# A change to a kernel

A Trainium2 kernel in raw Bass. Each change is traced through the code before it is run; then its result is given, and at the end why.

## The inputs

The reference program's inputs, by name, type and shape:

~~~text
L0_attn_x: float32 [2, 1024, 128]
L0_attn_Wq: float32 [128, 128]
L0_attn_bq: float32 [128]
L0_attn_Wk: float32 [128, 128]
L0_attn_bk: float32 [128]
L0_attn_Wv: float32 [128, 128]
L0_attn_bv: float32 [128]
L0_ffn_router_w: float32 [8, 128]
L0_ffn_w1: float32 [8, 128, 512]
L0_ffn_b1: float32 [8, 512]
L0_ffn_w2: float32 [8, 512, 128]
L0_ffn_b2: float32 [8, 128]
L0_c: float32 [2, 128]
L0_wmod: float32 [128, 768]
L1_attn_Wq: float32 [128, 1024]
L1_attn_Wk: float32 [128, 1024]
L1_attn_Wv: float32 [128, 1024]
L1_attn_Wo: float32 [1024, 128]
L1_attn_rel_emb: float32 [32, 16]
L1_ffn_wi: float32 [512, 128]
L1_ffn_bi: float32 [512]
L1_ffn_wo: float32 [128, 512]
L1_ffn_bo: float32 [128]
L1_ffn_lora_A: float32 [8, 16, 128]
L1_ffn_lora_B: float32 [8, 512, 16]
L1_ffn_gate_w: float32 [8, 128]
L1_ffn_gate_b: float32 [8]
L1_c: float32 [2, 128]
L1_wmod: float32 [128, 768]
~~~

## The kernel

This version passes the check below. Parts that the changes do not touch are left out, as marked.

~~~python
from contextlib import ExitStack
import numpy as np
import concourse.bass as bass
from concourse import mybir
F32 = mybir.dt.float32
F32R = mybir.dt.float32r
BF16 = mybir.dt.bfloat16
U32 = mybir.dt.uint32
ALU = mybir.AluOpType
ACT = mybir.ActivationFunctionType
AX = mybir.AxisListType
P = 128
B, S, D = 2, 1024, 128
TB = S // P
NT = B * TB
E = 8
F = 512
FC = F // P
N = B * S
CAP = -(-3 * N // (2 * E))
CT = CAP // P
H, DK = 16, 64
PAIRS = H // 2
R = 16
BUCKETS = 32
EPS = 1e-5
QK_SCALE = float(D) ** -0.5
NEG = -3.0e38
VEC = 2048
STRIP = S + (TB - 1) * P
CK = 512
STEPS = 4 * TB
UNIT = 2 * TB
ROWS = 64
def rel_one_hot():
    hot = np.zeros((BUCKETS, VEC), np.float32)
    for col in range(VEC - 1):
        rel = col - (S - 1)
        n = abs(rel)
        if n < 8:
            bucket = n
        else:
            bucket = min(8 + (n * n // 64).bit_length() - 1, 15)
        hot[bucket + (16 if rel > 0 else 0), col] = 1.0
    return hot
def build(nc, rel_hot, L0_attn_x, L0_attn_Wq, L0_attn_bq, L0_attn_Wk, L0_attn_bk, L0_attn_Wv, L0_attn_bv,
# ... lines 47 to 50 left out
    with ExitStack() as ctx:
        ctx.enter_context(nc.allow_non_contiguous_dma(reason="small weight rearrangements"))
        def sb(name, shape, dt=F32):
            return ctx.enter_context(nc.sbuf_tensor(name, shape, dt))
        def ps(name, cols):
            return ctx.enter_context(nc.psum_tensor(name, [P, cols], F32))
        def sem(name):
            return ctx.enter_context(nc.semaphore(name))
        slots_in = nc.dram_tensor("slots_in", (E * CAP + N, D), F32, kind="Internal").ap()
        slots_out = nc.dram_tensor("slots_out", (E * CAP, D), F32, kind="Internal").ap()
        x_saved = nc.dram_tensor("x_saved", (N, D), F32, kind="Internal").ap().rearrange("(t p) d -> p t d", p=P)
        bias_vec = nc.dram_tensor("bias_vec", (H, VEC), F32, kind="Internal")
        with nc.sbuf_tensor("x", [P, NT, D], F32) as x:
            pass
        h_high = sb("h_high", [P, N], F32R)
        with nc.sbuf_tensor("arena", [P, PAIRS * N], F32) as arena:
# ... lines 67 to 72 left out
        mod = sb("mod", [P, 2, B, 4, D])
# ... lines 74 to 79 left out
        QS = sb("QS", [P, 2, 2, S], F32R)
        KS = sb("KS", [P, 2, 2, 2, S], F32R)
# ... lines 82 to 93 left out
        ctxT = arena[:, :].rearrange("p (a n) -> p a n", a=PAIRS)
        def part(region, at, n):
            return region[:, at:at + n]
        w1 = part(arena, 0, E * F).rearrange("p (e f) -> p e f", e=E)
        w2 = part(arena, 4096, E * F).rearrange("p (e c d) -> p e c d", e=E, c=FC)
        slotT = part(arena, 8192, E * CAP)
        slot_rows = part(arena, 11264, E * CAP).rearrange("p (t d) -> p t d", t=E * CT)
        wmod = [part(arena, 14336, 768), part(arena, 15104, 768)]
        siluT = part(arena, 15872, 4)
        before = part(arena, 15876, 64).bitcast(BF16)
# ... lines 104 to 142 left out
        rel_sb = arena[32:32 + BUCKETS, 8192 + VEC:8192 + VEC + H]
        zero_rows = part(arena, 11264, E * CAP)
        SC = [ps("SC0", 2 * 512), ps("SC1", 2 * 512)]
        PT = [ps("PTA", 512), ps("PTB", 512)]
        CX = ps("CX", 512)
        MI = ps("MI", 512)
        CX0 = [CX[:, 0:P], MI[:, 0:P]]
        four = [PT[0][:, :], PT[1][:, :], CX[:, :], MI[:, :]]
        four_sc = [SC[0][:, 0:512], SC[0][:, 512:1024], SC[1][:, 0:512], SC[1][:, 512:1024]]
        sems = {}
        def ev(name):
            if name not in sems:
                sems[name] = ctx.enter_context(nc.semaphore("s_" + name))
            return sems[name]
        C_B1, C_BQ, C_BK, C_BI, C_C, C_RW, C_GW, NROWS = 0, 32, 33, 34, 38, 42, 50, 58
        WI, LA, WO, LB = 0, 4, 5, 9
        def bc_rows(ap, n):
            return ap.unsqueeze(2).to_broadcast([ap.shape[0], ap.shape[1], n])
        def bc_tiles(ap, n):
            return ap.unsqueeze(1).to_broadcast([ap.shape[0], n, ap.shape[1]])
        def tiles(b):
            return slice(b * TB, (b + 1) * TB)
        fills0 = [(kind, b, half) for b in range(B) for kind in "qkv" for half in range(2)]
        def out_of(f):
            mine = [g for g in range(f + 1) if (fills0[g][0] == "v") == (fills0[f][0] == "v")]
            return ("v0_out" if fills0[f][0] == "v" else "qk0_out"), len(mine)
        def load_strips(sp, copy, p):
            sp.dma_start(strips[:, copy, :, :],
                         bass.AP(bias_vec, p * (2 * VEC), [[1, P], [VEC, 2], [1, STRIP]])).then_inc(ev("strips%d" % copy), 16)
        def load_weights(sp, p):
            for n, w in enumerate((L1_attn_Wq, L1_attn_Wk, L1_attn_Wv)):
                sp.dma_start(wpair[:, n, :], w[:, bass.ts(p, P)]).then_inc(ev("ld_pair"), 16)
        def stack_half(sp, u, half):
            b, n = (u % 2, u) if isinstance(u, int) else (u[1], 2 * u[0] + u[1])
            for k in range(2):
                sp.wait_ge(ev("low_out"), 4 * n + 2 * half + k + 1)
                at = slice(half * 512, half * 512 + 512)
                for hd in range(2):
                    mine = slice(hd * DK, hd * DK + DK)
                    for side in range(2):
                        rows_ = slice(side * DK, side * DK + DK)
                        if k == 0:
                            sp.dma_start(QS[rows_, b, hd, at].bitcast(F32),
                                         stage_of(u, half)[mine, side, :].bitcast(F32)).then_inc(ev("stacked_q"), 16)
                        else:
                            sp.dma_start(KS[rows_, b, hd, :, at].bitcast(F32),
                                         stage_of(u, half)[mine, 2:4, :].bitcast(F32)).then_inc(ev("stacked_k"), 16)
        def pair_dma(sp, p, last=False):
            sp.wait_ge(ev("scores"), STEPS * p)
            for half in range(2):
# ... lines 193 to 204 left out
        def chunk_bank(u, c):
            return four[c % 4] if isinstance(u, int) else MI[:, :]
        def stage_of(u, q):
            return stage1 if isinstance(u, int) and q == 1 else stage[:, :, :]
        def has_chunk(i, last):
            return i < STEPS and i % 2 == 0 and i % UNIT < 12 and not (last and i >= UNIT)
        def act_chunk(act, u, c):
            b, n = (u % 2, u) if isinstance(u, int) else (u[1], 2 * u[0] + u[1])
            kind, q = chunks[c]
            act.wait_ge(ev("proj_full"), 6 * n + c + 1)
            if kind == "v":
                act.copy(V1[:, b, 4 * q:4 * q + 4, :].rearrange("p t d -> p (t d)"), chunk_bank(u, c)).then_inc(ev("high_out"), 1)
                return
            k = 0 if kind == "q" else 2
            if not isinstance(u, int):
                act.wait_ge(ev("stacked_" + kind), 64 * (2 * n + q))
            act.mul(stage_of(u, q)[:, k, :], chunk_bank(u, c), -1.0 if kind == "q" else 1.0).then_inc(ev("high_out"), 1)
        def act_step(act, p, i, first=False, last=False):
            n = STEPS * p + i
            G = STEPS // 2
# ... lines 225 to 243 left out
            if has_chunk(i, last):
                act_chunk(act, (p + i // UNIT, (i // UNIT + 1) % 2), i % UNIT // 2)
        def pair_act(act, p, first=False, last=False):
            for i in range(STEPS):
                act_step(act, p, i, first, last)
        def dve_chunk(dve, u, c):
            n = u if isinstance(u, int) else 2 * u[0] + u[1]
            kind, q = chunks[c]
            if kind == "v":
                return
            k = 0 if kind == "q" else 2
            dve.wait_ge(ev("high_out"), 6 * n + c + 1)
            dve.scalar_tensor_tensor(out=stage_of(u, q)[:, k + 1, :], in0=chunk_bank(u, c), scalar=-1.0 if kind == "q" else 1.0,
                                     in1=stage_of(u, q)[:, k, :].bitcast(F32), op0=ALU.mult, op1=ALU.subtract).then_inc(ev("low_out"), 1)
        def dve_step(dve, p, i, first=False, last=False):
            n = STEPS * p + i
            if i % 2 == 0 and not (first and i < 6):
# ... lines 261 to 265 left out
                dve.tensor_tensor(arena[:, bass.ds(pair * N + gg * P, P)],
                                  bass.AP(CX, P - 1, [[512, P], [-1, P]]),
                                  bass.AP(Rsb, (g % 2) * P + P - 1, [[2 * P, P], [-1, P]]), ALU.mult).then_inc(ev("ctx_out"), 1)
            if i < STEPS:
                b, qt, hd = i // UNIT, (i % UNIT) // 2, i % 2
                dve.wait_ge(ev("scores"), n + 1)
                if i % UNIT == 0:
                    dve.wait_ge(ev("strips%d" % b), 16 * (p + 1) if isinstance(p, int) else p * 16 + 16)
                at = (TB - 1 - qt) * P
                dve.sem_inc(ev("minimum_started"), 1)
# ... lines 276 to 286 left out
            if i % 2 == 0 and not (first and i < 2) and i < STEPS + 2:
# ... lines 288 to 293 left out
                dve.tensor_copy(rwide[:, j // 2, :, :], rinv[:, j:j + 2].unsqueeze(2).to_broadcast([P, 2, DK])).then_inc(ev("rinv_done"), 1)
        def pair_dve(dve, p, first=False, last=False):
            for i in range(STEPS):
                dve_step(dve, p, i, first, last)
        def pe_chunk(pe, u, c):
            b, n = (u % 2, u) if isinstance(u, int) else (u[1], 2 * u[0] + u[1])
            kind, q = chunks[c]
            if c == 0 and b == 0:
                pe.wait_ge(ev("w_split"), (u[0] if not isinstance(u, int) else 0) + 1)
            bank = chunk_bank(u, c)
            if isinstance(u, int):
                if c >= 4:
                    pe.wait_ge(ev("low_out"), c - 3)
            elif c >= 1 and chunks[c - 1][0] != "v":
                pe.wait_ge(ev("low_out"), 4 * n + c)
            else:
                pe.wait_ge(ev("high_out"), 6 * n + c)
            at = b * S + q * CK
            if kind == "v":
                for t in range(4):
                    ins = pe.matmul(bank[:, t * P:(t + 1) * P], hT[:, at + t * P:at + (t + 1) * P], wpair[:, 2, :],
                                    start=True, stop=True)
            else:
                for n, (hp, wp) in enumerate(((0, 0), (1, 0), (0, 1))):
                    rhs = h_parts[hp][:, at:at + CK]
                    if kind == "q":
                        rhs = bass.AP(h_parts[hp], at + P - 1, [[N, P], [P, CK // P], [-1, P]])
                    ins = pe.matmul(bank, wsplit[:, wp, "qk".index(kind), :], rhs, start=(n == 0), stop=(n == 2))
            ins.then_inc(ev("proj_full"), 1)
        def pe_step(pe, p, i, first=False, last=False):
            n = STEPS * p + i
            G = STEPS // 2
            if i < STEPS:
                b, qt, hd = i // UNIT, (i % UNIT) // 2, i % 2
                if i % UNIT == 0:
                    pe.wait_ge(ev("stacked_q"), p * 256 + 128 * (b + 1))
                    pe.wait_ge(ev("stacked_k"), p * 256 + 128 * (b + 1))
                if not (first and i < 2):
                    pe.wait_ge(ev("exp_done"), n - 1)
                lhs = QS[:, b, hd, qt * P:(qt + 1) * P]
                for k in range(2):
                    for part_ in range(2):
                        ins = pe.matmul(SC[hd][:, k * 512:(k + 1) * 512], lhs, KS[:, b, hd, part_, k * 512:(k + 1) * 512],
                                        start=(part_ == 0), stop=(part_ == 1))
                ins.then_inc(ev("scores"), 1)
            if not (first and i < 2) and i < STEPS + 2:
                j = (i - 2) % STEPS
                pe.wait_ge(ev("exp_done"), n - 1)
                for half in range(2):
                    if not (first and i < 3):
                        pe.wait_ge(ev("ptA_out" if half == 0 else "ptB_out"), n - 2)
                    for t in range(4):
                        ins = pe.transpose(PT[half][:, t * P:(t + 1) * P],
                                           probs[:, j % 2, (4 * half + t) * P:(4 * half + t + 1) * P], ident[:, :])
                    ins.then_inc(ev("ptA_full" if half == 0 else "ptB_full"), 1)
            if has_chunk(i, last):
                if not (first and i < 4):
                    pe.wait_ge(ev("r_out"), G * p + i // 2 - 1)
                pe_chunk(pe, (p + i // UNIT, (i // UNIT + 1) % 2), i % UNIT // 2)
            if not (first and i < 4):
                g, half = i // 2 - 2, i % 2
                gg = g % G
                vb = gg // TB
                pe.wait_ge(ev("ptA_out" if half == 0 else "ptB_out"), STEPS * p + 2 * g + 2)
                if half == 0 and not (first and g < 1):
                    pe.wait_ge(ev("ctx_out"), G * p + g)
                for t in range(4 * half, 4 * half + 4):
# ... lines 361 to 366 left out
            if i % 2 == 1 and not (first and i < 3) and i < STEPS + 3:
# ... lines 368 to 377 left out
                pe.transpose(MI[:, 0:P], rwide[:, g % 2, :, :].rearrange("p h d -> p (h d)"),
                             ident[:, :]).then_inc(ev("r_full"), 1)
        def pair_pe(pe, p, first=False, last=False):
            for i in range(STEPS):
                pe_step(pe, p, i, first, last)
        block = ctx.enter_context(nc.Block())
        @block.sync
        def _(sp):
# ... lines 386 to 390 left out
            sp.dma_start(rows[C_C + 2:C_C + 4, :], L1_c).then_inc(ev("ld_rows"), 16)
            sp.dma_start(rows[C_RW:C_RW + E, :], L0_ffn_router_w).then_inc(ev("ld_rows"), 16)
            sp.dma_start(rows[C_GW:C_GW + E, :], L1_ffn_gate_w).then_inc(ev("ld_rows"), 16)
            for b in range(B):
# ... lines 395 to 401 left out
            sp.dma_start(wmod[1], L1_wmod).then_inc(ev("ld_wmod1"), 16)
            sp.dma_start(w1, L0_ffn_w1.rearrange("e d f -> d e f")).then_inc(ev("ld_w1"), 16)
            sp.dma_start(w2, L0_ffn_w2.rearrange("e (c f) d -> f e c d", c=FC)).then_inc(ev("ld_w2"), 16)
            sp.dma_start(b2b, L0_ffn_b2.unsqueeze(0).to_broadcast([P, E, D])).then_inc(ev("ld_b2"), 16)
            sp.wait_ge(ev("zeros"), 1)
            sp.dma_start(slots_in[0:E * CAP, :].rearrange("(p r) d -> p (r d)", p=P), zero_rows).then_inc(ev("slots_zeroed"), 16)
            sp.wait_ge(ev("vec_ready"), 4)
            sp.dma_start(bias_vec.ap(), vec_sb).then_inc(ev("vec_stored"), 16)
            sp.wait_ge(ev("vec_stored"), 16)
            load_weights(sp, 0)
            sp.wait_ge(ev("pv0"), NT)
            sp.wait_ge(ev("scores0"), NT)
            load_strips(sp, 0, 0)
            load_strips(sp, 1, 0)
            sp.wait_ge(ev("scattered"), 16 * NT)
            sp.dma_start(slot_rows, slots_in[0:E * CAP, :].rearrange("(t p) d -> p t d", p=P)).then_inc(ev("slots_loaded"), 16)
            for e in range(E):
                sp.wait_ge(ev("expert_out"), e + 1)
                sp.dma_start(slots_out[e * CAP:(e + 1) * CAP, :].rearrange("(t p) d -> p t d", p=P),
                             slot_rows[:, e * CT:(e + 1) * CT, :]).then_inc(ev("slots_stored"), 16)
            for b in range(B):
                sp.wait_ge(ev("x_quarter"), 2 * b + 2)
                sp.dma_start(x_saved[:, tiles(b), :], x[:, tiles(b), :]).then_inc(ev("x_saved%d" % b), 16)
            for half in range(2):
                stack_half(sp, 0, half)
            pair_dma(sp, 0)
            with sp.Fori(1, PAIRS - 1) as p:
                pair_dma(sp, p)
            pair_dma(sp, PAIRS - 1, last=True)
            sp.wait_ge(ev("proj_full"), 12 * PAIRS)
            sp.dma_start(x[:, :, :], x_saved).then_inc(ev("x_back"), 16)
# ... lines 433 to 452 left out
            def link(ins):
                steps[0] += 1
                ins.then_inc(ev("pool_step"), 1)
                pool.wait_ge(ev("pool_step"), steps[0])
# ... lines 457 to 518 left out
        def _(act):
# ... lines 520 to 524 left out
            act.copy(w0T.rearrange("p w d -> p (w d)"), SC[0][:, 0:384]).then_inc(ev("w0T_ready"), 1)
            def norm_roots(n, batches=(0, 1)):
                for b in batches:
                    act.wait_ge(ev("var_ready"), 2 * n + b + 1)
                    act.activation(st[:, 3, tiles(b)], st[:, 2, tiles(b)], ACT.Sqrt).then_inc(ev("root_ready"), 1)
            def norm_out(n, batches=(0, 1)):
                layer, m = n // 2, 2 * (n % 2)
                if n == 0:
                    act.wait_ge(ev("modc_ready"), 2)
                for k in [2 * b + half for b in batches for half in range(2)]:
                    act.wait_ge(ev("h_turned"), 4 * n + k + 1)
                    act.activation(hT[:, k * 512:(k + 1) * 512], four_sc[k], ACT.Identity,
                                   scale=modc[:, layer, m + 1, k // 2:k // 2 + 1],
                                   bias=modc[:, layer, m, k // 2:k // 2 + 1]).then_inc(ev("hT_ready"), 1)
                    if n == 2:
                        act.wait_ge(ev("hT_ready"), 4 * n + k + 1)
                        act.wait_ge(ev("x_saved%d" % (k // 2)), 16)
                        act.copy(h_high[:, k * 512:(k + 1) * 512], hT[:, k * 512:(k + 1) * 512]).then_inc(ev("h_high"), 1)
            norm_roots(0)
            for k in range(4):
                act.wait_ge(ev("mod_full"), k + 1)
                act.copy(mod[:, k // 2, k % 2, :, :].rearrange("p m d -> p (m d)"), four_sc[k]).then_inc(ev("mod_copied"), 1)
            norm_out(0)
            for k in range(4):
                act.wait_ge(ev("vec_full"), k + 1)
                act.mul(vec_sb[:, k * 512:(k + 1) * 512], four[k][0:H, :], -1.0).then_inc(ev("vec_ready"), 1)
            act.wait_ge(ev("gates_ready"), 1)
            n_qk = 0
            for f, (kind, b, half) in enumerate(fills0):
                if kind == "v":
                    continue
                act.wait_ge(ev("proj0_full"), f + 1)
                dst, col = (q0T, C_BQ) if kind == "q" else (k0T, C_BK)
                act.activation(dst[:, b * S + half * 512:b * S + half * 512 + 512], four[f % 4], ACT.Identity,
                               bias=cols[:, col:col + 1]).then_inc(ev("qk0_out"), 1)
                n_qk += 1
            for i in range(NT + 2):
                if i < NT:
                    w = (i % TB + 1) * P
                    act.wait_ge(ev("nmax0"), i + 1)
                    if i >= 2:
                        act.wait_ge(ev("pt0B_full"), i - 1)
                    act.activation(probs[:, i % 2, 0:w], SC[i % 2][:, 0:w], ACT.Exp, bias=nmax[:, i % 4:i % 4 + 1],
                                   scale=QK_SCALE, accum_out=rsum[:, i % 8:i % 8 + 1]).then_inc(ev("exp0"), 1)
                if i >= 2:
                    j = i - 2
                    m = min(j % TB + 1, 4)
                    act.wait_ge(ev("pt0A_full"), j + 1)
                    if j >= 4:
                        act.wait_ge(ev("pv0"), j - 3)
                    act.copy(tmp[:, (j % 4) * TB:(j % 4) * TB + m, :].rearrange("p k q -> p (k q)"),
                             PT[0][:, 0:m * P]).then_inc(ev("pt0A_out"), 1)
            norm_roots(1)
            norm_out(1)
            act.wait_ge(ev("logits_shifted"), 1)
            act.activation(rt[:, 1, :, :], rt[:, 0, :, :], ACT.Exp).then_inc(ev("router_exp"), 1)
            for k in range(0, 6, 2):
                act.wait_ge(ev("slots_turned"), k + 1)
                act.copy(slotT[:, k * 512:(k + 1) * 512], four[k % 4]).then_inc(ev("slotT_act"), 1)
            for e in range(E):
                for c in range(FC):
                    act.wait_ge(ev("hidden_full"), e * FC + c + 1)
                    if e >= 2:
                        act.wait_ge(ev("expert_full"), e - 1)
                    act.activation(gelu[:, e % 2, c, 0:CAP], four_sc[c][:, 0:CAP], ACT.Gelu,
                                   bias=cols[:, e * FC + c:e * FC + c + 1]).then_inc(ev("gelu_out"), 1)
            norm_roots(2, (0,))
            norm_out(2, (0,))
            for c in range(6):
                act_chunk(act, 0, c)
                if c == 0:
                    norm_roots(2, (1,))
            norm_out(2, (1,))
            pair_act(act, 0, first=True)
            with act.Fori(1, PAIRS - 1) as p:
                pair_act(act, p)
            pair_act(act, PAIRS - 1, last=True)
            for i in range(STEPS, STEPS + 5):
                act_step(act, PAIRS - 1, i)
            norm_roots(3, (0,))
            act.wait_ge(ev("ffn_turned"), 1)
            act.copy(wT[:, 0:8, :].rearrange("p w d -> p (w d)"), SC[0][:, :]).then_inc(ev("wT_ready"), 1)
            act.copy(wT[:, 8:13, :].rearrange("p w d -> p (w d)"), SC[1][:, 0:640]).then_inc(ev("wT_ready"), 1)
            norm_roots(3, (1,))
            norm_out(3)
            act.wait_ge(ev("logits_shifted"), 2)
            act.activation(rt[:, 1, :, :], rt[:, 0, :, :], ACT.Exp).then_inc(ev("router_exp"), 1)
            for k in range(4):
                act.wait_ge(ev("low_full"), k + 1)
                if k >= 1:
                    act.wait_ge(ev("masked"), 2 * k)
                act.copy(lowrank[0], MI[:, :]).then_inc(ev("low_ready"), 1)
                for j in range(2):
                    for c in range(FC):
                        n = k * 8 + j * FC + c
                        act.wait_ge(ev("inter_full"), n + 1)
                        if k >= 1 and j == 0 and c == 0:
                            act.wait_ge(ev("y_full"), k)
                        act.activation(act_r[:, j, c, :], four_sc[n % 4], ACT.Relu,
                                       bias=cols[:, C_BI + c:C_BI + c + 1]).then_inc(ev("relu_out"), 1)
        @block.vector
        def _(dve):
            steps = [0]
            def link(ins):
                steps[0] += 1
                ins.then_inc(ev("dve_step"), 1)
                dve.wait_ge(ev("dve_step"), steps[0])
# ... lines 632 to 634 left out
            link(dve.reciprocal(siluT, siluT))
            tt(siluT, siluT, cols[:, C_C:C_C + 4], ALU.mult).then_inc(ev("silu_ready"), 1)
            def norm_variance(n, b):
                for t in range(b * TB, b * TB + TB):
                    ins = dve.bn_aggr(mv[:, t, :], bst[:, t, :])
                link(ins)
                ts(st[:, 2, tiles(b)], mv[:, tiles(b), 1], EPS, None, ALU.add).then_inc(ev("var_ready"), 1)
            def norm_stats(n, batches=(0, 1)):
                for b in batches:
                    if n == 0:
                        dve.wait_ge(ev("ld_x%d" % b), 16)
                    for t in range(b * TB, b * TB + TB):
                        ins = dve.bn_stats(bst[:, t, :], x[:, t, :])
                    link(ins)
                    norm_variance(n, b)
            def norm_rows(n, batches=(0, 1)):
                for b in batches:
                    dve.wait_ge(ev("var_ready"), 2 * n + b + 1)
                    dve.wait_ge(ev("root_ready"), 2 * n + b + 1)
                    root, var = st[:, 3, tiles(b)], st[:, 2, tiles(b)]
                    link(dve.reciprocal(st[:, 4, tiles(b)], root))
                    link(tt(st[:, 4, tiles(b)], st[:, 4, tiles(b)], var, ALU.mult))
                    link(tt(st[:, 4, tiles(b)], st[:, 4, tiles(b)], root, ALU.add))
                    link(ts(st[:, 4, tiles(b)], st[:, 4, tiles(b)], 0.5, None, ALU.mult))
                    link(dve.reciprocal(st[:, 5, tiles(b)], st[:, 4, tiles(b)]))
                    for t in range(b * TB, b * TB + TB):
                        ins = ts(h[:, t, :], x[:, t, :], mv[:, t, 0:1], st[:, 5, t:t + 1], ALU.subtract, ALU.mult)
                        if t % 4 == 3:
                            ins.then_inc(ev("h_ready"), 1)
# ... lines 664 to 675 left out
            link(tt(gates, g_up, g_down, ALU.add))
            ts(mod[:, 0, :, 2, :], mod[:, 0, :, 2, :], 1.0, None, ALU.add).then_inc(ev("gates_ready"), 1)
            dve.wait_ge(ev("gates_ready"), 1)
            dve.wait_ge(ev("ld_bv"), 16)
            for f, (kind, b, half) in enumerate(fills0):
# ... lines 681 to 683 left out
                t0 = b * TB + 4 * half
                tt(v0[:, t0:t0 + 4, :], four[f % 4].rearrange("p (t d) -> p t d", d=D), bc_tiles(bvb, 4),
                   ALU.add).then_inc(ev("v0_out"), 1)
            dve.wait_ge(ev("consts"), 8)
            for i in range(NT + 4):
                if i < NT:
# ... lines 690 to 692 left out
                    link(red(st[:, 6, i:i + 1], SC[i % 2][:, 0:w], AX.X, ALU.max))
                    ts(nmax[:, i % 4:i % 4 + 1], st[:, 6, i:i + 1], -QK_SCALE, None, ALU.mult).then_inc(ev("nmax0"), 1)
                if 2 <= i < NT + 2:
                    j = i - 2
# ... lines 697 to 700 left out
                            dve.wait_ge(ev("pv0"), j - 3)
                        dve.tensor_copy(tmp[:, (j % 4) * TB + 4:(j % 4) * TB + 4 + m, :].rearrange("p k q -> p (k q)"),
                                        PT[1][:, 0:m * P]).then_inc(ev("pt0B_out"), 1)
                if i >= 4:
                    j = i - 4
                    dve.wait_ge(ev("pv0"), j + 1)
                    link(dve.reciprocal(rinv[:, j % 4:j % 4 + 1], rsum[:, j % 8:j % 8 + 1]))
                    link(dve.scalar_tensor_tensor(out=Rsb[:, 0, :], in0=CX0[j % 2],
                                                  scalar=rinv[:, j % 4:j % 4 + 1], in1=mod[:, 0, j // TB, 0, :],
                                                  op0=ALU.mult, op1=ALU.mult))
                    ins = tt(x[:, j, :], x[:, j, :], Rsb[:, 0, :], ALU.add)
                    ins.then_inc(ev("att0_out"), 1)
                    dve.wait_ge(ev("att0_out"), j + 1)
                if i == TB + 4:
                    norm_stats(1, (0,))
            norm_stats(1, (1,))
            norm_rows(1)
            def router_probs(n):
                lg = MI[:, 0:NT * E].rearrange("p (t e) -> p t e", e=E)
                dve.wait_ge(ev("logits_full"), n + 1)
                if n == 1:
                    dve.wait_ge(ev("ld_ffn"), 16 * 9)
                    link(tt(rt[:, 0, :, :], lg, bc_tiles(gbb, NT), ALU.add))
                else:
                    link(dve.tensor_copy(rt[:, 0, :, :], lg))
                link(red(st[:, 7, :], rt[:, 0, :, :], AX.X, ALU.max))
                tt(rt[:, 0, :, :], rt[:, 0, :, :], bc_rows(st[:, 7, :], E), ALU.subtract).then_inc(ev("logits_shifted"), 1)
                dve.wait_ge(ev("router_exp"), n + 1)
                link(red(st[:, 6, :], rt[:, 1, :, :], AX.X, ALU.add))
                link(dve.reciprocal(st[:, 6, :], st[:, 6, :]))
                link(tt(rt[:, 0, :, :], rt[:, 1, :, :], bc_rows(st[:, 6, :], E), ALU.mult))
            def first_max(best, hot):
                link(red(best, rt[:, 0, :, :], AX.X, ALU.max))
                link(tt(rt[:, 1, :, :], rt[:, 0, :, :], bc_rows(best, E), ALU.is_equal))
                link(tt(rt[:, 1, :, :], rt[:, 1, :, :], bc_tiles(iota8, NT), ALU.mult))
                link(red(st[:, 6, :], rt[:, 1, :, :], AX.X, ALU.min))
                link(tt(hot, bc_tiles(iota8, NT), bc_rows(st[:, 6, :], E), ALU.is_equal))
            router_probs(0)
            first_max(st[:, 7, :], rt[:, 2, :, :])
            dve.tensor_copy(hot1b[:, 1:, :], rt[:, 2, :, :]).then_inc(ev("hot_ready"), 1)
            link(tt(rt[:, 3, :, :], rt[:, 2, :, :], bc_tiles(iota_c, NT), ALU.mult))
            link(red(st[:, 5, :], rt[:, 3, :, :], AX.X, ALU.add))
            dve.wait_ge(ev("ranks_full"), 1)
            link(tt(rt[:, 3, :, :], rt[:, 2, :, :], MI[:, P:2 * P].rearrange("p (t e) -> p t e", e=E), ALU.mult))
            link(red(st[:, 4, :], rt[:, 3, :, :], AX.X, ALU.add))
            link(ts(st[:, 3, :], st[:, 4, :], float(CAP), None, ALU.is_lt))
            link(tt(st[:, 7, :], st[:, 7, :], st[:, 3, :], ALU.mult))
            link(tt(st[:, 6, :], st[:, 4, :], st[:, 5, :], ALU.add))
            link(tt(st[:, 6, :], st[:, 6, :], iota_n, ALU.subtract))
            link(tt(st[:, 6, :], st[:, 6, :], st[:, 3, :], ALU.mult))
            link(tt(slot_s, st[:, 6, :], iota_n, ALU.add))
            link(ts(st[:, 4, :], st[:, 4, :], float(CAP - 1), None, ALU.min))
            tt(slot_g, st[:, 4, :], st[:, 5, :], ALU.add).then_inc(ev("slot_numbers"), 1)
            for k in range(1, 6, 2):
                dve.wait_ge(ev("slots_turned"), k + 1)
                dve.tensor_copy(slotT[:, k * 512:(k + 1) * 512], four[k % 4]).then_inc(ev("slotT_dve"), 1)
            dve.wait_ge(ev("ld_b2"), 16)
            for e in range(E):
                dve.wait_ge(ev("expert_full"), e + 1)
                tt(slot_rows[:, e * CT:(e + 1) * CT, :], PT[e % 2][:, 0:CAP].rearrange("p (t d) -> p t d", d=D),
                   bc_tiles(b2b[:, e, :], CT), ALU.add).then_inc(ev("expert_out"), 1)
            for b in range(B):
                for q in (2 * b, 2 * b + 1):
                    quarter = slice(4 * q, 4 * q + 4)
                    dve.wait_ge(ev("gathered%d" % q), 16 * 4)
                    for t in range(4 * q, 4 * q + 4):
                        ins = dve.scalar_tensor_tensor(out=tmp1[:, t, :], in0=tmp1[:, t, :], scalar=st[:, 7, t:t + 1],
                                                       in1=mod[:, 0, b, 3, :], op0=ALU.mult, op1=ALU.mult)
                    link(ins)
                    ins = tt(x[:, quarter, :], x[:, quarter, :], tmp1[:, quarter, :], ALU.add)
# ... lines 771 to 776 left out
                if b == 0:
                    norm_rows(2, (0,))
            for c in range(3):
                dve_chunk(dve, 0, c)
            norm_rows(2, (1,))
            for c in range(3, 6):
                dve_chunk(dve, 0, c)
            pair_dve(dve, 0, first=True)
            with dve.Fori(1, PAIRS - 1) as p:
                pair_dve(dve, p)
            pair_dve(dve, PAIRS - 1, last=True)
            for i in range(STEPS, STEPS + 6):
                dve_step(dve, PAIRS - 1, i)
            dve.wait_ge(ev("x_back"), 16)
            for k in range(4):
                dve.wait_ge(ev("wo_full"), k + 1)
                y = tmp1[:, 0:4, :]
                link(tt(y, four[k].rearrange("p (t d) -> p t d", d=D), bc_tiles(mod[:, 1, k // 2, 0, :], 4), ALU.mult))
                link(tt(x[:, 4 * k:4 * k + 4, :], x[:, 4 * k:4 * k + 4, :], y, ALU.add))
                if k % 2 == 1:
                    norm_stats(3, (k // 2,))
                    norm_rows(3, (k // 2,))
            router_probs(1)
            first_max(st[:, 7, :], rt[:, 2, :, :])
            link(dve.scalar_tensor_tensor(out=rt[:, 0, :, :], in0=rt[:, 2, :, :], scalar=-2.0, in1=rt[:, 0, :, :],
                                          op0=ALU.mult, op1=ALU.add))
            first_max(st[:, 5, :], rt[:, 3, :, :])
            link(tt(rt[:, 3, :, :], rt[:, 3, :, :], rt[:, 2, :, :], ALU.subtract))
            ts(st[:, 4, :], st[:, 5, :], 1.0, None, ALU.mult).then_inc(ev("hot2_ready"), 1)
            dve.wait_ge(ev("hot2_ready"), 1)
            link(tt(st[:, 7, :], st[:, 7, :], st[:, 5, :], ALU.add))
            def write_out(k):
                dve.wait_ge(ev("y_full"), k + 1)
                y = h[:, 4 * k:4 * k + 4, :]
                dve.scalar_tensor_tensor(out=y, in0=bc_tiles(bob, 4), scalar=2.0,
                                         in1=CX[:, :].rearrange("p (t d) -> p t d", d=D), op0=ALU.mult, op1=ALU.add).then_inc(ev("y_out"), 1)
                dve.wait_ge(ev("y_out"), k + 1)
                for t in range(4):
                    ins = dve.scalar_tensor_tensor(out=y[:, t, :], in0=y[:, t, :], scalar=st[:, 7, 4 * k + t:4 * k + t + 1],
                                                   in1=mod[:, 1, k // 2, 3, :], op0=ALU.mult, op1=ALU.mult)
                link(ins)
                tt(x[:, 4 * k:4 * k + 4, :], x[:, 4 * k:4 * k + 4, :], y, ALU.add).then_inc(ev("y_ready"), 1)
            def spread(k):
                for j in range(2):
                    dve.tensor_copy(hot_wide[:, j, :, :].rearrange("p t (e r) -> p t e r", e=E),
                                    rt[:, 2 + j, 4 * k:4 * k + 4, :].unsqueeze(3).to_broadcast([P, 4, E, R])).then_inc(ev("hot_wide"), 1)
            spread(0)
            for k in range(4):
# ... lines 825 to 827 left out
                for j in range(2):
# ... lines 829 to 831 left out
                    tt(masked[:, j, 0, :], PT[j][:, :], lowrank[0].bitcast(F32), ALU.mult)
                    tt(masked[:, j, 1, :], PT[j][:, :], lowrank[1].bitcast(F32), ALU.mult).then_inc(ev("masked"), 1)
                if k + 1 < 4:
                    spread(k + 1)
# ... lines 836 to 842 left out
        def _(pe):
            mm = pe.matmul
            def keep_clock(bank, n):
                for _ in range(n):
                    mm(bank[:, 0:P], ident[:, :], ident[:, :], start=True, stop=True)
# ... lines 848 to 868 left out
            ins.then_inc(ev("modc_full"), 1)
            def norm(n, batches=(0, 1)):
                for k in [2 * b + half for b in batches for half in range(2)]:
                    if k > 0 and n != 2:
                        keep_clock(four_sc[k], 7 if k == 2 else 2)
                    pe.wait_ge(ev("h_ready"), 4 * n + k + 1)
                    for t in range(4):
                        ins = pe.transpose(four_sc[k][:, t * P:(t + 1) * P], h[:, 4 * k + t, :], ident[:, :])
                    ins.then_inc(ev("h_turned"), 1)
# ... lines 878 to 882 left out
            for k in range(4):
                mm(four[k][0:H, :], rel_sb, hot_sb[:, k * 512:(k + 1) * 512], start=True, stop=True).then_inc(ev("vec_full"), 1)
            pe.wait_ge(ev("vec_ready"), 4)
            for f, (kind, b, half) in enumerate(fills0):
# ... lines 887 to 927 left out
                    if n > 4:
                        ins.then_inc(ev("pt0B_full"), 1)
                if i >= 3:
                    j = i - 3
                    pe.wait_ge(ev("pt0A_out"), j + 1)
                    nB = sum(1 for a in range(j + 1) if a % TB >= 4)
                    if nB:
                        pe.wait_ge(ev("pt0B_out"), nB)
                    if j >= 2:
                        pe.wait_ge(ev("att0_out"), j - 1)
                    n = j % TB + 1
                    for t in range(n):
                        ins = mm(CX0[j % 2], tmp[:, (j % 4) * TB + t, :],
                                 v0[:, j // TB * TB + t, :], start=(t == 0), stop=(t == n - 1))
                    ins.then_inc(ev("pv0"), 1)
            keep_clock(four_sc[3], 32)
            norm(1)
            def logits(n, col, batches=(0, 1)):
                keep_clock(four[0], 4)
                pe.wait_ge(ev("hT_ready"), 4 * (2 * n + 1) + 2 * batches[-1] + 2)
                for t in range(batches[0] * TB, batches[-1] * TB + TB):
                    ins = mm(MI[:, t * E:(t + 1) * E], hT[:, t * P:(t + 1) * P], cols[:, col:col + E], start=True, stop=True)
                if batches[-1] == 1:
                    ins.then_inc(ev("logits_full"), 1)
            logits(0, C_RW)
            pe.wait_ge(ev("hot_ready"), 1)
            for t in range(NT):
                mm(MI[:, P + t * E:2 * P], ones, hot1b[:, t:t + 1, :].to_broadcast([P, NT - t, E]),
                   start=(t == 0), stop=False, skip_group_check=True)
            ins = mm(MI[:, P:2 * P], before, hot1b[:, 1:, :].rearrange("p t e -> p (t e)"), start=False, stop=True,
                     skip_group_check=True)
            ins.then_inc(ev("ranks_full"), 1)
            pe.wait_ge(ev("scattered"), 16 * NT)
            keep_clock(four_sc[3], 8)
            pe.wait_ge(ev("slots_loaded"), 16)
            pe.wait_ge(ev("slot_numbers"), 1)
            for k in range(6):
                if k >= 4:
                    pe.wait_ge(ev("slotT_act" if k % 2 == 0 else "slotT_dve"), (k - 4) // 2 + 1)
                for t in range(4):
                    ins = pe.transpose(four[k % 4][:, t * P:(t + 1) * P], slot_rows[:, 4 * k + t, :], ident[:, :])
                ins.then_inc(ev("slots_turned"), 1)
            pe.wait_ge(ev("slotT_act"), 3)
            pe.wait_ge(ev("slotT_dve"), 3)
            pe.wait_ge(ev("ld_w1"), 16)
            pe.wait_ge(ev("ld_w2"), 16)
            for e in range(E + 1):
                if e < E:
                    for c in range(FC):
                        if e >= 1:
                            pe.wait_ge(ev("gelu_out"), (e - 1) * FC + c + 1)
                        mm(four_sc[c][:, 0:CAP], w1[:, e, c * P:(c + 1) * P], slotT[:, e * CAP:(e + 1) * CAP],
                           start=True, stop=True).then_inc(ev("hidden_full"), 1)
                if e >= 1:
                    d = e - 1
                    pe.wait_ge(ev("gelu_out"), d * FC + FC)
                    if d >= 2:
                        pe.wait_ge(ev("expert_out"), d - 1)
                    for t in range(CT):
                        for c in range(FC):
                            ins = mm(PT[d % 2][:, t * P:(t + 1) * P], gelu[:, d % 2, c, t * P:(t + 1) * P], w2[:, d, c, :],
# ... lines 989 to 991 left out
            pe.wait_ge(ev("gathered1"), 16 * 4)
            keep_clock(four_sc[3], 24)
            norm(2, (0,))
            pe.wait_ge(ev("h_split"), 2)
            for c in range(6):
                pe_chunk(pe, 0, c)
            norm(2, (1,))
            pe.wait_ge(ev("h_split"), 4)
            pe.wait_ge(ev("low_out"), 4)
            pe.wait_ge(ev("high_out"), 6)
            pair_pe(pe, 0, first=True)
            with pe.Fori(1, PAIRS - 1) as p:
                pair_pe(pe, p)
# ... lines 1005 to 1007 left out
            pe.wait_ge(ev("ctx_out"), STEPS // 2 * PAIRS)
            pe.wait_ge(ev("ld_wo"), 16)
            for k in range(4):
                for t in range(4):
                    for a in range(PAIRS):
                        lhs = ctxT[:, a, (4 * k + t) * P:(4 * k + t + 1) * P]
                        ins = mm(four[k][:, t * P:(t + 1) * P], lhs, woall[:, a, :], start=(a == 0), stop=(a == PAIRS - 1))
                ins.then_inc(ev("wo_full"), 1)
            pe.wait_ge(ev("ld_ffn"), 16 * 9)
            for n in range(13):
                ins = pe.transpose(SC[n // 8][:, (n % 8) * P:(n % 8) * P + P], raw[:, n, :], ident[:, :])
            ins.then_inc(ev("ffn_turned"), 1)
            pe.wait_ge(ev("wT_ready"), 2)
            for b in range(B):
                norm(3, (b,))
                logits(1, C_GW, (b,))
            def base(k):
                pe.wait_ge(ev("ffn_h_split"), k + 1)
                for c in range(FC):
                    if k >= 1:
                        pe.wait_ge(ev("relu_out"), 8 * k - 3 + c)
                    for n, (wp, hp) in enumerate(passes):
                        mm(four_sc[c], w_parts[:, 0, wp, c * P:(c + 1) * P], h_ffn[hp][:, k * 512:(k + 1) * 512],
                           start=(n == 0), stop=False, skip_group_check=True)
            pe.wait_ge(ev("ffn_w_split"), 2)
            base(0)
            pe.wait_ge(ev("logits_shifted"), 2)
            def choices(k):
                if k >= 1:
                    pe.wait_ge(ev("low_split"), k)
                mm(MI[:, :], wT[:, LA, :], hT[:, k * 512:(k + 1) * 512], start=True, stop=True).then_inc(ev("low_full"), 1)
                for j in range(2):
                    if k == 0 and j == 0:
                        keep_clock(CX, 10)
                    pe.wait_ge(ev("hot_wide"), 2 * k + j + 1)
                    if k >= 1:
# ... lines 1044 to 1071 left out
_INS = ['L0_attn_x', 'L0_attn_Wq', 'L0_attn_bq', 'L0_attn_Wk', 'L0_attn_bk', 'L0_attn_Wv', 'L0_attn_bv',
# ... lines 1073 to 1076 left out
def kernel(**inputs):
# ... lines 1078 to 1082 left out
    for name in ["rel_hot"] + _INS:
        a = rel_one_hot() if name == "rel_hot" else np.ascontiguousarray(inputs[name])
        arrays["in_" + name] = a
        args.append(nc.dram_tensor("in_" + name, a.shape, mybir.dt.from_np(a.dtype), kind="ExternalInput").ap())
    args.append(nc.dram_tensor("out_0", (B, S, D), F32, kind="ExternalOutput").ap())
# ... lines 1088 to 1091 left out
~~~

## The check

Each version is built for the chip and then run in the instruction-level simulator with its race detector on. The run must end, and the outputs must be finite and agree with the reference within bounds. A version can fail by a data race, a semaphore race, a deadlock, NaN or inf, wrong values, a read of memory that it has not written, or a refusal by the build. The simulator fills memory that was never written with NaN and refuses most reads of bytes that still belong to an earlier tile.

## Change 1, to the kernel above

~~~diff
--- before.py
+++ after.py
@@ -174,7 +174,7 @@
                 sp.dma_start(wpair[:, n, :], w[:, bass.ts(p, P)]).then_inc(ev("ld_pair"), 16)
         def stack_half(sp, u, half):
             b, n = (u % 2, u) if isinstance(u, int) else (u[1], 2 * u[0] + u[1])
-            for k in range(2):
+            for k in ((1, 0) if isinstance(u, int) and half == 1 else (0, 1)):
                 sp.wait_ge(ev("low_out"), 4 * n + 2 * half + k + 1)
                 at = slice(half * 512, half * 512 + 512)
                 for hd in range(2):
@@ -325,8 +325,10 @@
             G = STEPS // 2
             if i < STEPS:
                 b, qt, hd = i // UNIT, (i % UNIT) // 2, i % 2
+                if first and i == TB:
+                    pe.wait_ge(ev("stacked_q"), 128)
                 if i % UNIT == 0:
-                    pe.wait_ge(ev("stacked_q"), p * 256 + 128 * (b + 1))
+                    pe.wait_ge(ev("stacked_q"), 64 if first and i == 0 else p * 256 + 128 * (b + 1))
                     pe.wait_ge(ev("stacked_k"), p * 256 + 128 * (b + 1))
                 if not (first and i < 2):
                     pe.wait_ge(ev("exp_done"), n - 1)
@@ -414,7 +416,10 @@
             load_strips(sp, 0, 0)
             load_strips(sp, 1, 0)
             sp.wait_ge(ev("scattered"), 16 * NT)
-            sp.dma_start(slot_rows, slots_in[0:E * CAP, :].rearrange("(t p) d -> p t d", p=P)).then_inc(ev("slots_loaded"), 16)
+            for half in range(2):
+                at = half * E * CT // 2
+                sp.dma_start(slot_rows[:, at:at + E * CT // 2, :],
+                             slots_in[at * P:(at + E * CT // 2) * P, :].rearrange("(t p) d -> p t d", p=P)).then_inc(ev("slots_loaded%d" % half), 16)
             for e in range(E):
                 sp.wait_ge(ev("expert_out"), e + 1)
                 sp.dma_start(slots_out[e * CAP:(e + 1) * CAP, :].rearrange("(t p) d -> p t d", p=P),
@@ -574,8 +579,9 @@
                         act.wait_ge(ev("pv0"), j - 3)
                     act.copy(tmp[:, (j % 4) * TB:(j % 4) * TB + m, :].rearrange("p k q -> p (k q)"),
                              PT[0][:, 0:m * P]).then_inc(ev("pt0A_out"), 1)
-            norm_roots(1)
-            norm_out(1)
+            for b in range(B):
+                norm_roots(1, (b,))
+                norm_out(1, (b,))
             act.wait_ge(ev("logits_shifted"), 1)
             act.activation(rt[:, 1, :, :], rt[:, 0, :, :], ACT.Exp).then_inc(ev("router_exp"), 1)
             for k in range(0, 6, 2):
@@ -605,8 +611,9 @@
             act.wait_ge(ev("ffn_turned"), 1)
             act.copy(wT[:, 0:8, :].rearrange("p w d -> p (w d)"), SC[0][:, :]).then_inc(ev("wT_ready"), 1)
             act.copy(wT[:, 8:13, :].rearrange("p w d -> p (w d)"), SC[1][:, 0:640]).then_inc(ev("wT_ready"), 1)
+            norm_out(3, (0,))
             norm_roots(3, (1,))
-            norm_out(3)
+            norm_out(3, (1,))
             act.wait_ge(ev("logits_shifted"), 2)
             act.activation(rt[:, 1, :, :], rt[:, 0, :, :], ACT.Exp).then_inc(ev("router_exp"), 1)
             for k in range(4):
@@ -713,8 +720,9 @@
                     dve.wait_ge(ev("att0_out"), j + 1)
                 if i == TB + 4:
                     norm_stats(1, (0,))
+            norm_rows(1, (0,))
             norm_stats(1, (1,))
-            norm_rows(1)
+            norm_rows(1, (1,))
             def router_probs(n):
                 lg = MI[:, 0:NT * E].rearrange("p (t e) -> p t e", e=E)
                 dve.wait_ge(ev("logits_full"), n + 1)
@@ -940,8 +948,7 @@
                         ins = mm(CX0[j % 2], tmp[:, (j % 4) * TB + t, :],
                                  v0[:, j // TB * TB + t, :], start=(t == 0), stop=(t == n - 1))
                     ins.then_inc(ev("pv0"), 1)
-            keep_clock(four_sc[3], 32)
-            norm(1)
+            keep_clock(four_sc[3], 14)
             def logits(n, col, batches=(0, 1)):
                 keep_clock(four[0], 4)
                 pe.wait_ge(ev("hT_ready"), 4 * (2 * n + 1) + 2 * batches[-1] + 2)
@@ -949,7 +956,9 @@
                     ins = mm(MI[:, t * E:(t + 1) * E], hT[:, t * P:(t + 1) * P], cols[:, col:col + E], start=True, stop=True)
                 if batches[-1] == 1:
                     ins.then_inc(ev("logits_full"), 1)
-            logits(0, C_RW)
+            for b in range(B):
+                norm(1, (b,))
+                logits(0, C_RW, (b,))
             pe.wait_ge(ev("hot_ready"), 1)
             for t in range(NT):
                 mm(MI[:, P + t * E:2 * P], ones, hot1b[:, t:t + 1, :].to_broadcast([P, NT - t, E]),
@@ -959,9 +968,11 @@
             ins.then_inc(ev("ranks_full"), 1)
             pe.wait_ge(ev("scattered"), 16 * NT)
             keep_clock(four_sc[3], 8)
-            pe.wait_ge(ev("slots_loaded"), 16)
+            pe.wait_ge(ev("slots_loaded0"), 16)
             pe.wait_ge(ev("slot_numbers"), 1)
             for k in range(6):
+                if k == 3:
+                    pe.wait_ge(ev("slots_loaded1"), 16)
                 if k >= 4:
                     pe.wait_ge(ev("slotT_act" if k % 2 == 0 else "slotT_dve"), (k - 4) // 2 + 1)
                 for t in range(4):
~~~

### Trace

1. Hunks in order.
 (a) `stack_half`: for integer `u` and half 1, the K stacking goes ahead of the Q stacking (`QS`, `KS`, `stage1`, `stacked_q`, `stacked_k`, `low_out`).
 (b) `pe_step`: the first step waits for `stacked_q` 64; a new wait for 128 stands at `first and i == TB`.
 (c) SP: the `slot_rows` load becomes two DMAs on `slots_loaded0` and `slots_loaded1`.
 (d) ACT: layer-0 second norm, roots and outputs go per batch.
 (e) ACT: `norm_out(3)` is split around `norm_roots(3, (1,))`.
 (f) DVE: `norm_rows(1)` is split around `norm_stats(1, (1,))`.
 (g) PE: `keep_clock` goes from 32 to 14; `norm(1)` and `logits(0)` go per batch.
 (h) PE: `slots_loaded0` before the transposes, `slots_loaded1` at k = 3.

2. Hunk (a), the waits. For u = 0, n = 0 and b = 0. Half 0 keeps k = 0 (`low_out` 1, four Q DMAs) then k = 1 (`low_out` 2, four K DMAs). Half 1 now takes k = 1 (`low_out` 4, four K DMAs) then k = 0 (`low_out` 3, already met, four Q DMAs). Could SP block? DVE raises `low_out` four times through `dve_chunk(dve, 0, c)`, and its waits are on `high_out` alone, not on stacking, so SP goes through. Sources are right too: `low_out` 4 covers every Q and K chunk of unit 0. Each group adds 2 heads x 2 sides x 16 = 64, so both semaphores end at 128 for this unit.

3. Hunk (b), the bytes. At i = 0..7, qt = i // 2 is 0..3, so `QS[:, b, hd, qt * P:(qt + 1) * P]` stays in columns 0..511, which is half 0. At i = 8, qt = 4 starts half 1, and TB = 8 puts the wait for 128 there. `KS` is read whole and `stacked_k` 128 is still awaited at i = 0. The column split is right, if 64 means "half 0 of Q has landed".

4. Does 64 mean that? `stacked_q` is one semaphore. Half 0's four Q DMAs raise it by 64 in total, and half 1's four raise the same name by another 64. For the wait to be tied to half 0, half 1's Q DMAs would have to be issued after half 0's had completed, or after the PE passed the wait. In between, SP waits on `low_out` 2, 4 and 3 only. Those come from DVE on unit 0's chunks, whose chain is `proj_full`, `high_out`, `low_out`; `act_chunk` waits on `"stacked_" + kind` only under `if not isinstance(u, int)`. So nothing printed makes SP wait for `stacked_q` before it issues the second four.

5. Can the order of one SP queue stand in for that? The Trainium skill's page "DMA: Bandwidth & Descriptors" says the opposite: completion is not FIFO per issuing engine, and two DMAs in flight sharing one semaphore can fill each other's count. Eight DMAs, each adding up to 16 in single steps, can reach 64 with some of half 0's still missing, for example 48 from three of half 0 and 16 from one of half 1.

6. Does the second wait at i = 0 close it? `stacked_k` at 128 shows that all eight K DMAs of the unit landed, but PE comes to that wait only after the wait for `stacked_q` 64. The first fault is the wait itself: different increments can meet it.

7. Did the old wait have this weakness? It asked for 128 when only eight DMAs had been issuable: the next unit's stacking needs `low_out` 5, which comes from a chunk that `pe_step` issues after its step-0 wait. So 128 was the full total. The wait `64 * (2 * n + q)` in `act_chunk` with n = 1, q = 1 is 192; the following group cannot issue before that chunk's own `low_out`. The old counts are exact; the new 64 is not. The `pair_dma` lines partly left out come after these DMAs in SP order and cannot order them.

8. Hunks (c) and (h). CAP = 384, CT = 3, E * CT = 24, so at = 0 and 12, and rows 0..1535 and 1536..3071 map to tiles 0..11 and 12..23. Transposes at k = 0..2 read tiles 0..11, and k = 3 starts at tile 12, behind `slots_loaded1`. Each semaphore has one DMA. The names are separate, so no count is shared. DVE's writes to `slot_rows` follow `expert_full`, after all transposes.

9. Hunks (d), (f) and (g). DVE `norm_rows(1, (0,))` waits for `var_ready` 3 (made at i = 12) and `root_ready` 3, given by ACT's `norm_roots(1, (0,))`. It then gives `h_ready` 5 and 6; PE turns k = 0, 1 to `h_turned` 5, 6; ACT gives `hT_ready` 5, 6. `logits(0, C_RW, (0,))` waits for 4 * 1 + 0 + 2 = 6: met without batch 1. Batch 1 needs `var_ready` 4, then `hT_ready` 8. No cycle appears. The `MI` bank: DVE's last `CX0[1]` read precedes `h_ready` 5, so logits cannot collide with it, and each logits matmul is a closed group.

10. Hunk (e). ACT's `norm_out(3, (0,))` waits for `h_turned` 13 and 14. PE reaches `norm(3, (0,))` after `wT_ready` 2, which ACT has just given; DVE's `norm_rows(3, (0,))` needs `root_ready` 7, given before `ffn_turned`. DVE's later batch waits on `wo_full`, all issued earlier by PE. This closes.

11. Weighing. The norm splits and the slot split hold. The wait for `stacked_q` 64 can be met by increments of the half-1 Q DMAs, with no order between them and it. The forecast is that the semaphore race will be reported.

Verdict before the run: it fails with a semaphore race (chance of passing: 8 in 100).

### Result

The version failed with a semaphore race.

~~~text
SemaphoreRace: PE (I-4766) waits for semaphore $129 s_stacked_q >= 64, which can be met by SP (I-109) (incremented it to 16), SP (I-110) (incremented it to 32), SP (I-111) (incremented it to 48), SP (I-112) (incremented it to 64) and also by SP (I-112) (incremented it to 64), SP (I-124) (incremented it to 80), SP (I-125) (incremented it to 96), SP (I-126) (incremented it to 112): on hardware the wait may pass after either.
~~~

## Trying a fix

Steps 4 and 5: `I-109` to `I-112` are half 0's four Q DMAs, and `I-124` to `I-126` belong to half 1, all on `s_stacked_q`. SP must await 64 between them. Separately, hunk (e) unguards `MI`: batch-0 logits may overtake DVE's `four[3]` read; `var_ready` 8 restores that order.

~~~diff
--- before.py
+++ after.py
@@ -177,4 +177,6 @@
             for k in ((1, 0) if isinstance(u, int) and half == 1 else (0, 1)):
                 sp.wait_ge(ev("low_out"), 4 * n + 2 * half + k + 1)
+                if isinstance(u, int) and half == 1 and k == 0:
+                    sp.wait_ge(ev("stacked_q"), 64)
                 at = slice(half * 512, half * 512 + 512)
                 for hd in range(2):
@@ -1032,4 +1034,6 @@
             for b in range(B):
                 norm(3, (b,))
+                if b == 0:
+                    pe.wait_ge(ev("var_ready"), 8)
                 logits(1, C_GW, (b,))
             def base(k):
~~~

Half 1's Q increments now follow the 64 counted ones, and unit 1's follow 128 through ACT's `stacked_q` wait. DVE reaches `var_ready` 8 without needing batch-0 logits, so the `MI` guard adds no cycle. The remaining risk is left-out storage: `stage1` is now read past step 0, and a writer of the same bytes may have relied on the old wait. A pass is more likely than not. Chance of passing: 77 in 100.

The patched version passed the check.

The run confirms that the patched version passes the simulator's check; it was not run on a chip. The SP wait cures the shared count and keeps the early start, but half 1's Q DMAs no longer overlap half 0's. The `MI` guard also holds batch-0 logits behind DVE's batch-1 variance, later than that read needs, and no run tested it alone. The remark on `stage1` was a guess at left-out storage.

## Why change 1 failed

The rule is the message's own, a wait that different increments can meet, and the Trainium skill's page "DMA: Bandwidth & Descriptors" gives the reason: DMAs in flight that share a semaphore can fill each other's count. Before the change the wait asked for the full total, 128.

For `MI`, a write must be ordered after the other engine's last read of that bank. `norm_roots(3, (1,))` ahead of all of `norm_out(3)` gave that order, because it waits for `var_ready` 8, which DVE raises after it has read `four[3]`.

The trace in hindsight. Steps 4 and 5 decided it, and step 7 correctly explains why 128 was sound; its remark on later groups leans partly on the left-out lines of `pair_dma`. The trace does not test the new wait for 128 at `i == TB` against unit 1's increments. ACT's wait for `stacked_q` 128 likely orders them after the counted ones, since the left-out `chunks` list appears to start with Q.

Step 10 rightly finds that nothing blocks, but it tests no bank, so "This closes" is false as a verdict on the hunk. Step 11 is false in "The norm splits and the slot split hold", as far as the norm split of hunk (e) goes. With `norm_out(3, (0,))` early, `hT_ready` 14 can arrive after DVE's k = 1 pass, so `logits(1, C_GW, (0,))` may write `MI` columns 0 to 63 before DVE reads `four[3]`, which is `MI`, at k = 3. This second hazard follows from the printed code; the message does not show it, and it was not run separately. The patched version guards it.

To carry over. When a wait on a semaphore shared by several DMAs is lowered to a partial total, check that no later DMA on that semaphore can be issued before the wait passes, unless it is ordered after the increments that the wait counts. When a stage is split per batch, check which bank reads the later wait had been protecting.
